# A change to a kernel

A Trainium2 kernel in raw Bass. Each change is traced through the code before it is run; then its result is given, and at the end why.

## The inputs

The reference program's inputs, by name, type and shape:

~~~text
x: float32 [3125, 64]
src: int32 [100000]
dst: int32 [100000]
edge_attr_16: float32 [100000, 16]
edge_attr_32: float32 [100000, 32]
edge_type_3: int32 [100000]
node_type_2: int32 [3125]
L0_gnn_W1: float32 [2, 64, 64]
L0_gnn_b1: float32 [2, 64]
L0_gnn_W2: float32 [2, 64, 64]
L0_gnn_b2: float32 [2, 64]
L0_gnn_W3: float32 [2, 64, 64]
L0_gnn_b3: float32 [2, 64]
L0_gnn_W4: float32 [2, 64, 64]
L0_gnn_b4: float32 [2, 64]
L0_gnn_W5: float32 [3, 16, 64]
L0_gnn_b5: float32 [3, 64]
L1_gnn_We: float32 [32, 64]
L1_gnn_be: float32 [64]
L1_gnn_Wm: float32 [64, 64]
L1_gnn_bm: float32 [64]
~~~

## The kernel

This version passes the check below. Parts that the changes do not touch are left out, as marked.

~~~python
import concourse.bass as bass
from concourse import mybir
from contextlib import ExitStack
N_NODES = 3125
N_EDGES = 100000
C = 64
F0, F1 = 16, 32
T_EDGE = 3
P = 128
NP = 125
NT = N_NODES // NP
CH = 512
TILES = CH // P
# ... lines 14 to 17 left out
ROWS = EP // ROW
# ... lines 19 to 24 left out
BOUNDS = (0, 6, 12, 18, 23, 25)
BATCH = 4
# ... lines 27 to 41 left out
PE_EDGES = 2 * P
# ... lines 43 to 50 left out
PICKED = sorted([*range(0, CHUNKS, 2), 13, 25, 37, 49, 61, 73, 85])
# ... lines 52 to 57 left out
def gnn_program(nc, t, out):
    f32, bf16, f16, i32 = mybir.dt.float32, mybir.dt.bfloat16, mybir.dt.float16, mybir.dt.int32
    ALU, ACT, AX = mybir.AluOpType, mybir.ActivationFunctionType, mybir.AxisListType
    ctx = ExitStack()
    with ctx:
        def sb(name, shape, dt=f32):
            return ctx.enter_context(nc.sbuf_tensor(name, shape, dt))
# ... lines 65 to 80 left out
        d_run0 = scratch("d_run0", [EP + 1, C])
        d_x1 = scratch("d_x1", [N_NODES, C])
        d_run1 = scratch("d_run1", [EP + 1, 2 * C])
        d_before = scratch("d_before", [C * HALF, 1])
        d_own = scratch("d_own", [C * HALF, 1])
        ident = sb("ident", [P, P])
        half_sum = sb("half_sum", [P, 2])
        type_of_row = sb("type_of_row", [P, 1])
        ones = sb("ones", [NP, P])
        zeros = sb("zeros", [P, 1792])
        merge = sb("merge", [P, 2, P])
        slot_i = sb("slot_i", [P, KT], i32)
        slot_of = sb("slot_of", [P, KT])
        pick_i = sb("pick_i", [P, NT], i32)
        pick_of = sb("pick_of", [NP, NT])
# ... lines 96 to 103 stand in the diff
        typed = [sb(f"typed{k}", [P, 2, NT, C]) for k in range(2)]
        x_typed = [b[0:C + 1, :, :, :].rearrange("p a i c -> p (a i c)")[:, 0:N_NODES]
                   for b in typed]
        x_sb = sb("x_sb", [NP, NT, C])
        H_all = sb("H", [P, NT, 4 * C])
        H = H_all[0:NP, :, :]
        node_i = sb("node_i", [P, NT], i32)
        node = sb("node", [NP, NT])
        keys = sb("keys", [NP, ROWS], i32)
        full_rows = sb("full_rows", [NP, NT])
        row_i = sb("row_i", [P, NT], i32)
        block1 = sb("block1", [P, NT * ROW])
        found_all = block1[:, :].bitcast(i32).rearrange("p (i k) -> p i k", i=NT)
        found = found_all[0:NP, :, :]
        ntype_all = sb("ntype_i", [NP, N_NODES], i32)
        ntype_i = ntype_all[0:C + 1, :]
        le = [sb(f"le{k}", [NP, ROWS], bf16) for k in range(4)]
        sign = [sb(f"sign{k}", [NP, ROWS], bf16) for k in range(2)]
# ... lines 122 to 159 left out
        feat = [sb(f"feat{s}", [P, CH]) for s in range(2)]
        featm = [sb(f"featm{s}", [P, CH]) for s in range(2)]
# ... lines 162 to 173 left out
        before, y, down, mexp = h3d, q2_sb, msg, run
# ... lines 175 to 191 left out
        slots, parts = ([zeros[:, :].bitcast(f16)[:, b * PAIR_EDGES:(b + 1) * PAIR_EDGES] for b in at]
                        for at in (range(SLOTS), range(SLOTS, SLOTS + 2)))
        hot = [b[0:NP, :].bitcast(bf16).rearrange("p (k e) -> p k e", k=KT) for b in (late_all, edge_lists)]
        table = [ntype_all[:, :].bitcast(bf16)[:, q * 2 * KT * C:(q + 1) * 2 * KT * C].rearrange("p (i c) -> p i c", c=C)
                 for q in range(3)]
        hot0 = hot
        both_parts = typed[0][0:NP, :, :, :].rearrange("p a i c -> p (a i c)").bitcast(bf16)
        table0 = [part.rearrange("p (i c) -> p i c", c=2 * C)
                  for part in (both_parts[:, 0:NT * 2 * C], both_parts[:, NT * 2 * C:2 * NT * 2 * C], ntype_all[:, :].bitcast(bf16)[:, 0:NT * 2 * C])]
        left0 = typed[1][0:NP, :, :, :].rearrange("p a i c -> p (a i c)").rearrange("p (i c) -> p i c", c=2 * C)
        H_by_table = H[:, :, C:3 * C].rearrange("p i (c w) -> p i w c", w=2)
        def by_table(ap):
            return ap.rearrange("p i (w c) -> p i w c", w=2)
        feat1 = feat + featm
        relu = relu + [prod[0][:, :]]
        own = [b[:, :, :].rearrange("p j c -> p (j c)") for b in inj]
# ... lines 208 to 215 stand in the diff
        std = sb("std", [NP, NT])
# ... lines 217 to 224 stand in the diff
        wide = [pb(f"wide{s}", 2 * CH) for s in range(2)]
        bank = [pb(f"bank{b}", CH) for b in range(4)]
        q_sum = [wide[0][:, s * CH:(s + 1) * CH] for s in range(2)]
        p_pick = [wide[1][:, s * CH:(s + 1) * CH] for s in range(2)]
        p_inj, p_num, p_prob, p_out0 = bank
        p_m, p_decay, p_out1 = bank[0:3], bank[3], wide[0]
        p_hot = [wide[1][:, s * CH:(s + 1) * CH] for s in range(2)]
        s_const, s_nodes, s_edges = sem("s_const"), sem("s_nodes"), sem("s_edges")
        s_w24, s_w31 = sem("s_w24"), sem("s_w31")
        s_wzero, s_weights, s_ones = sem("s_wzero"), sem("s_weights"), sem("s_ones")
        s_keys, s_iota, s_zeros = sem("s_keys"), sem("s_iota"), sem("s_zeros")
        s_half, s_signs = sem("s_half"), sem("s_signs")
        s_typed, s_proj, s_sel = sem("s_typed"), sem("s_proj"), sem("s_sel")
        s_h24, s_h3, s_rowlists, s_lists = sem("s_h24"), sem("s_h3"), sem("s_rowlists"), sem("s_lists")
        s_row_i, s_end, s_shift = sem("s_row_i"), sem("s_end"), sem("s_shift")
        s_first_i, s_last_i, s_injzero, s_inj = sem("s_first_i"), sem("s_last_i"), sem("s_injzero"), sem("s_inj")
        s_fix, s_fixed, s_mbcol, s_mbps, s_mb_i = sem("s_fix"), sem("s_fixed"), sem("s_mbcol"), sem("s_mbps"), sem("s_mb_i")
# ... lines 242 to 252 left out
        s_cut, s_square, s_squared, s_var, s_sqrt, s_x1, s_x1_out = (sem("s_cut"), sem("s_square"), sem("s_squared"),
# ... lines 254 to 268 left out
        s_feats, s_fT, s_fTsb, s_y = sem("s_feats"), sem("s_fT"), sem("s_fTsb"), sem("s_y")
# ... lines 270 to 272 left out
        def nodes_at(g):
            return slice(BOUNDS[g], BOUNDS[g + 1])
        def size(g):
            return BOUNDS[g + 1] - BOUNDS[g]
        def group_of(i):
            return sum(i >= b for b in BOUNDS[1:])
        def batches(g):
            return [(g, n, a, min(a + BATCH, size(g))) for n, a in enumerate(range(0, size(g), BATCH))]
# ... lines 281 to 291 left out
        def rows_of_unit(u):
            first, last = PICKED[2 * u:2 * u + 2][0], PICKED[2 * u:2 * u + 2][-1]
            rows = d_pick[first:last + 1:max(last - first, 1), :].rearrange("(o a) e -> o a e", o=1)
            return rows.to_broadcast([P, columns_of(u) // PE_EDGES, PE_EDGES])
# ... lines 296 to 308 left out
        def _(sp):
            sp.dma_start(keys[:, :], t["keys"].to_broadcast([NP, ROWS])).then_inc(s_keys, 16)
# ... lines 311 to 313 left out
            sp.dma_start(ntype_i[:, :], t["node_type"].to_broadcast([C + 1, N_NODES])).then_inc(s_nodes, 16)
# ... lines 315 to 321 left out
            sp.dma_start(mid_i[:, :], t["mid"].to_broadcast([NP, 2])).then_inc(s_edges, 16)
# ... lines 323 to 325 left out
            sp.dma_start(ident[:, :], t["ident"]).then_inc(s_const, 16)
# ... lines 327 to 340 left out
            for n, rows in enumerate((d_slot, d_part)):
                sp.dma_start(rows, slot_rows[:, n * PE_EDGES:(n + 1) * PE_EDGES]).then_inc(s_slots, 16)
            sp.wait_ge(s_ones, 3)
            sp.dma_start(d_run0[EP:EP + 1, :], zeros[0:1, 0:C]).then_inc(s_lists, 16)
            sp.dma_start(d_run1[EP:EP + 1, 0:C], ones[0:1, 0:C]).then_inc(s_lists, 16)
            sp.dma_start(d_run1[EP:EP + 1, C:2 * C], zeros[0:1, 0:C]).then_inc(s_lists, 16)
            of_node = d_h24.rearrange("(i p) c -> p i c", i=NT)
            sp.wait_ge(s_sel, NT)
            for a, b in ((0, WHOLE), (WHOLE, NP)):
                sp.dma_start(of_node[a:b], H[a:b, :, C:3 * C]).then_inc(s_h24, 16)
            sp.wait_ge(s_wzero, 2)
            for h in range(2):
                b = h * C
                sp.dma_start(w5[b:b + T_EDGE * F0, b:b + C], t["W5"].rearrange("t f h -> (t f) h")).then_inc(s_weights, 16)
                sp.dma_start(w5[b + T_EDGE * F0:b + T_EDGE * (F0 + 1), b:b + C], t["b5"]).then_inc(s_weights, 16)
# ... lines 356 to 362 stand in the diff
            for u in range(SLOTS):
                sp.dma_start(slots_of_unit(u), rows_of_unit(u)).then_inc(slots_in[u], 16)
            for z in range(ZEROS_NEXT, ZEROS):
                sp.dma_start(flat[z], zeros[:, :]).then_inc(s_injzero, 16)
            def load_features0(s, r, of_edge):
                wait(sp, masked[s], r)
                for h in range(2):
                    sp.dma_start(types[s][h * C:(h + 1) * C, :],
                                 d_type[:, bass.ds(of_edge[h], CH)].to_broadcast([C, CH])).then_inc(feat_in[s], 16)
                    sp.dma_start(feat[s][h * C:h * C + T_EDGE * F0, :],
                                 t["ea16x3T"][:, bass.ds(of_edge[h], CH)]).then_inc(feat_in[s], 16)
            def load_keep(s, r, of_edge):
                wait(sp, keep_copied[s], r)
                wait(sp, h3_ready[s], r)
                for h in range(2):
                    sp.dma_start(keep[s][h * C:(h + 1) * C, :],
                                 d_keep[:, bass.ds(of_edge[h], CH)].to_broadcast([C, CH])).then_inc(keep_in[s], 16)
# ... lines 380 to 383 left out
            def halves(c):
                return [c * CH, c * CH + HALF]
            sp.wait_ge(s_lists, 96)
            for c in range(2):
                load_features0(c, 0, halves(c))
                load_keep(c, 0, halves(c))
            sp.wait_ge(s_injzero, 16 * ZEROS)
            sp.dma_start(idx[:, RING:CHUNKS, :], all_idx[:, RING:CHUNKS, :]).then_inc(s_idx[1], 16)
            def load_pick(u):
                sp.wait_ge(hot_ready[0], last_piece(u - SLOTS) + 1)
                sp.dma_start(slots_of_unit(u), rows_of_unit(u)).then_inc(slots_in[u % SLOTS], 16)
            sp.wait_ge(s_fix_row, 1)
            sp.wait_ge(s_inj, 16 * NT)
            sp.dma_start(d_inj[1:2, :], fix[0:1, :]).then_inc(s_fixed, 16)
            sp.wait_ge(s_fixed, 16)
            for c in range(2):
                load_inj(c, 0, c * (2 * CH))
            sp.dma_start(x_sb[:, :, :], t["x"].rearrange("(p i) c -> p i c", i=NT)).then_inc(s_fixed, 16)
            for c in range(2, CHUNKS):
                s, r = c % 2, c // 2
                for u in range(SLOTS, UNITS):
                    if c == max(2, first_piece(u) - AHEAD_PIECES - 3):
                        load_pick(u)
                load_features0(s, r, halves(c))
                load_inj(s, r, c * (2 * CH))
                load_keep(s, r, halves(c))
            def load_slots(u):
                if u >= SLOTS:
                    sp.wait_ge(hot_ready[u % 2], hot_base[u % 2] + 2 * ((u - SLOTS) // 2 + 1))
                sp.dma_start(slots[u % SLOTS], d_slot[2 * u:2 * u + 2, :].rearrange("(o a) e -> o (a e)", o=1)
                             .to_broadcast([P, PAIR_EDGES])).then_inc(slots_in[u % SLOTS], 16)
            def load_parts(u):
                sp.wait_ge(own_ready[u % 2], copies0[u % 2] + u // 2)
                sp.dma_start(parts[u % 2], d_part[2 * u:2 * u + 2, :].rearrange("(o a) e -> o (a e)", o=1)
                             .to_broadcast([P, PAIR_EDGES])).then_inc(parts_in[u % 2], 16)
            for u in range(SLOTS):
# ... lines 420 to 424 left out
            sp.dma_start(cut0[:, :], d_run0[CUT_ROW:CUT_ROW + 1, :].to_broadcast([NP, C])).then_inc(s_cut, 16)
            def load_features1(c):
                if c >= FEATS1:
                    sp.wait_ge(z_ready[c % 2], (c - FEATS1) // 2 + 1)
                for h in range(2):
                    sp.dma_start(feat1[c % FEATS1][h * C:h * C + F1, :],
                                 t["ea32T"][:, bass.ds(halves(c)[h], CH)]).then_inc(feat1_in[c % FEATS1], 16)
            def load_pen(s, r, of_edge):
                sp.wait_ge(s_lists, 96)
                wait(sp, before_ready[s], r)
                for h in range(2):
                    sp.dma_start(keep[s][h * C:(h + 1) * C, :],
                                 d_pen[:, bass.ds(of_edge[h], CH)].to_broadcast([C, CH])).then_inc(keep_in[s], 16)
            sp.wait_ge(s_ones1, 1)
            for c in range(FEATS1):
# ... lines 440 to 445 stand in the diff
                    sp.dma_start(d_x1.rearrange("(p i) c -> p i c", i=NT)[a:b, nodes_at(g), :], x1[a:b, nodes_at(g), :]).then_inc(s_x1_out, 16)
            for c in range(CHUNKS):
                if c % 2 == 0 and c // 2 + SLOTS < PAIRS:
                    load_slots(c // 2 + SLOTS)
                if c % 2 == 0 and c // 2 + 2 < PAIRS:
                    load_parts(c // 2 + 2)
                if c + FEATS1 < CHUNKS:
                    load_features1(c + FEATS1)
                if c + 2 < CHUNKS:
                    load_pen(c % 2, c // 2 + 1, halves(c + 2))
            for s in range(2):
                sp.wait_ge(stored[s], 16 * 2 * EACH)
            sp.dma_start(cut1[:, :, :], d_run1[CUT_ROW:CUT_ROW + 1, :].rearrange("a (q c) -> a q c", q=2).to_broadcast([NP, 2, C])).then_inc(s_cut, 16)
            for g in range(GROUPS):
                sp.wait_ge(s_x1, GROUPS + g + 1)
                sp.dma_start(out.rearrange("(p i) c -> p i c", i=NT)[:, nodes_at(g), :], x1[:, nodes_at(g), :]).then_inc(s_x1_out, 16)
            sp.wait_ge(s_x1_out, 3 * 16 * GROUPS)
        @block.gpsimd
        def _(pool):
            pool.iota(node_i[:, :], pattern=[[1, NT]], base=0, channel_multiplier=NT).then_inc(s_iota, 1)
            pool.iota(lane_i[:, :], pattern=[[0, 1]], base=0, channel_multiplier=HALF).then_inc(s_iota, 1)
            pool.iota(slot_i[:, :], pattern=[[1, KT]], base=0, channel_multiplier=KT).then_inc(s_iota, 1)
            pool.iota(pick_i[:, :], pattern=[[NP, NT]], base=0, channel_multiplier=1).then_inc(s_iota, 1)
# ... lines 469 to 473 left out
            for s in range(2):
                pool.memset(feat[s][:, :], 1.0).then_inc(s_ones, 1)
# ... lines 476 to 480 left out
            def gather0(c):
# ... lines 482 to 487 left out
                for h in range(2):
                    for j in range(tiles_of(c)):
                        at = h * TILES + j
                        pool.indirect_dma_start(out=ring[c % RING][:, j, h, :], out_offset=None, in_=d_h24,
                                                in_offset=bass.IndirectOffsetOnAxis(ap=idx[:, c, at:at + 1], axis=0)).then_inc(got_rows[c % RING], 16)
            def gather1(c):
                if c >= RING1:
                    pool.wait_ge(z_ready[c % 2], (c - RING1) // 2 + 1)
                for h in range(2):
                    for j in range(PE_J):
                        at = h * TILES + j
                        pool.indirect_dma_start(out=rows1[c % RING1][:, j, h, :], out_offset=None, in_=d_x1,
                                                in_offset=bass.IndirectOffsetOnAxis(ap=idx[:, c, at:at + 1], axis=0)).then_inc(got_rows[c % RING1], 16)
# ... lines 501 to 534 left out
        def _(act):
            act.wait_ge(s_half, 1)
            act.wait_ge(s_keys, 16)
            for n, i in enumerate(range(NT_DVE, NT)):
                if n >= 2:
                    act.wait_ge(s_signs, n - 1)
                act.activation(sign[n % 2][:, :], keys[:, :], ACT.Sign, bias=node_half[:, i:i + 1],
                               accum_out=full_rows[:, i:i + 1]).then_inc(s_signs, 1)
            for i in range(NT):
                act.wait_ge(s_proj, i + 1)
                act.activation(H[:, i, C:3 * C], bank[i % 4][0:NP, 0:2 * C], ACT.Copy).then_inc(s_sel, 1)
            for i in range(NT):
                act.wait_ge(s_proj, NT + i + 1)
                act.activation(H[:, i, :].rearrange("p (q c) -> p q c", q=4)[:, 0::3, :],
                               bank[(NT + i) % 4][0:NP, 0:2 * C].rearrange("p (q c) -> p q c", q=2), ACT.Copy).then_inc(s_sel, 1)
            act.wait_ge(s_sel, 2 * NT)
            act.activation(by_table(table0[0]), H_by_table, ACT.Copy).then_inc(s_rounded, 1)
            act.wait_ge(s_left, 1)
            act.activation(table0[1], left0, ACT.Copy).then_inc(s_rounded, 1)
# ... lines 554 to 556 left out
            def widen(s, r, c):
                act.wait_ge(prob_ready[s], r + 1)
                wait(act, probT[s], r)
                act.activation(prob_wide[s][:, :, :, :], prob[s][:, :, :, :].to_broadcast([P, TILES, 2, C]),
                               ACT.Copy).then_inc(wide_ready[s], 1)
            def copy_keep(s, r, c):
                act.wait_ge(keep_in[s], 32 * (r + 1))
                wait(act, run_ready[s], r)
                act.activation(keep_late[s][:, :], keep[s][:, :], ACT.Copy).then_inc(keep_copied[s], 1)
            def copy_q2(s, r, c):
                act.wait_ge(q2_ready[s], r + 1)
                wait(act, msg_ready[s], r)
                act.activation(q2_sb[s][:, :], q_sum[s], ACT.Copy).then_inc(q2_copied[s], 1)
            def copy_picked(u):
# ... lines 571 to 575 left out
                for which in range(2):
                    for h in range(2):
                        ins = act.activation(to[h * C:(h + 1) * C, :, which, :], of[which * C:(which + 1) * C, :, h, :], ACT.Copy)
                ins.then_inc(own_ready[u % 2], 1)
            def store0(s, r, c):
                act.wait_ge(runT[s], r + 1)
                wait(act, stored[s], 16 * r)
                act.activation(stage0[s][:, :, :].rearrange("p j c -> p (j c)"), p_out0[:, :], ACT.Copy).then_inc(staged[s], 1)
                act.wait_ge(staged[s], r + 1)
                act.dma_start(d_run0[bass.ds(2 * CH * c, 2 * CH), :].rearrange("(p j h) c -> p j (h c)", j=TILES, h=2),
                              stage0[s][:, :, :]).then_inc(stored[s], 16)
            for u in range(PICK_LEAD):
                copy_picked(u)
            for c in range(CHUNKS - 2):
                for work, d in ((exponents, -1), (copy_keep, 0), (widen, -1), (copy_q2, 0)):
                    if chunk_of(c + d):
                        work(*chunk_of(c + d))
                for u in range(PICK_LEAD, UNITS):
                    if last_piece(u) == AHEAD_PIECES + c + 1:
                        copy_picked(u)
                if chunk_of(c - 2):
                    store0(*chunk_of(c - 2))
            for work, back in ((exponents, 3), (copy_keep, 2), (widen, 3), (copy_q2, 2), (store0, 4), (exponents, 2), (widen, 2),
                               (copy_keep, 1), (copy_q2, 1), (exponents, 1), (store0, 3), (widen, 1), (store0, 2), (store0, 1)):
# ... lines 600 to 605 stand in the diff
                else:
                    act.wait_ge(s_square, g + 1)
                    src = centred[:, at, :]
                act.activation(sq[:, at, :], src, ACT.Square).then_inc(s_squared, 1)
                act.wait_ge(s_var, first + g + 1)
                act.activation(std[:, at], var[:, at], ACT.Sqrt).then_inc(s_sqrt, 1)
            for g in range(GROUPS):
                square_and_root(g, 0)
            act.wait_ge(s_x1, GROUPS)
            act.activation(table[0][:, 0:NT, :], x1, ACT.Copy).then_inc(s_rounded, 1)
            act.wait_ge(s_left, 3)
            act.activation(table[1][:, 0:NT, :], across, ACT.Copy).then_inc(s_rounded, 1)
            def messages(s, r, c):
                act.wait_ge(z_ready[s], r + 1)
                if c >= 3:
# ... lines 621 to 640 left out
            def store1(s, r, c):
                act.wait_ge(stored[s], 16 * (EACH + r))
                for q in range(2):
                    act.wait_ge(runT[s], EACH + 2 * r + q + 1)
                    act.activation(stage1[s][:, :, :, q, :], p_out1[:, q * CH:(q + 1) * CH].rearrange("p (j h c) -> p j h c", j=TILES, h=2),
                                   ACT.Copy).then_inc(staged[s], 1)
                act.wait_ge(staged[s], EACH + 2 * r + 2)
                act.dma_start(d_run1[bass.ds(2 * CH * c, 2 * CH), :].rearrange("(p j h) c -> p (j h c)", j=TILES, h=2),
                              stage1[s][:, :, :, :, :].rearrange("p j h q c -> p (j h q c)")).then_inc(stored[s], 16)
            for c in range(-2, CHUNKS + 1):
                if 0 <= c < CHUNKS:
                    for work in (decays, store_max, decay):
                        work(*chunk_of(c))
                if c + 2 < CHUNKS:
                    messages(*chunk_of(c + 2))
                if c >= 1:
                    store1(*chunk_of(c - 1))
            act.wait_ge(s_dmx, 1)
            act.activation(wgt[:, :, :], dmx[:, :, :], ACT.Exp).then_inc(s_wgt, 1)
            for g in range(GROUPS):
                if g >= 2:
# ... lines 662 to 668 stand in the diff
            pe.wait_ge(s_w24, 32)
            for i in range(NT):
                if i * NP in (0, FIRST):
                    pe.wait_ge(s_typed, 4 if i else 2)
                if i >= 4:
                    pe.wait_ge(s_sel, i - 3)
                for k in range(2):
                    ins = pe.matmul(bank[i % 4][0:NP, 0:2 * C], x_typed[k][:, i * NP:(i + 1) * NP], w_nodes[:, k, C:3 * C],
                                    start=(k == 0), stop=(k == 1))
                ins.then_inc(s_proj, 1)
            pe.wait_ge(s_w31, 64)
            for i in range(NT):
                pe.wait_ge(s_sel, NT + i - 3)
                for k in range(2):
                    ins = pe.matmul(bank[(NT + i) % 4][0:NP, 0:2 * C], x_typed[k][:, i:N_NODES:NT],
# ... lines 684 to 688 left out
            pe.matmul(wide[0][0:NP, 0:1], shift, end[:, NT - 1:NT], start=True, stop=True).then_inc(s_shift, 1)
            pe.wait_ge(s_ones, 3)
            pe.wait_ge(s_mbcol, 1)
            pe.matmul(bank[2][:, 0:1], ones[:, :], mb_col[:, :], start=True, stop=True).then_inc(s_mbps, 1)
            for i in range(NT):
                ins = pe.matmul(bank[0][0:1, 0:C], mid_mask[:, i:i + 1], H[:, i, 3 * C:4 * C], start=(i == 0), stop=(i == NT - 1))
            ins.then_inc(s_h3, 1)
            pe.wait_ge(s_weights, 16 * 10)
            pe.wait_ge(s_mb_i, 1)
            def add_rows(s, c, which):
                rows = [ring[c % RING][:, j, :, :].rearrange("p h c -> p (h c)") for j in range(TILES)]
                for j in range(tiles_of(c)):
                    ins = pe.matmul(q_sum[s][:, j:CH:TILES], rows[j][:, which:4 * C:2], ident[:, :], is_transpose=True,
                                    start=False, stop=True, skip_group_check=True)
                if c in PICKED:
                    n = PICKED.index(c)
                    at = n % 2 * PE_EDGES + which * P
                    ins = pe.matmul(q_sum[s][:, PE_J:CH:TILES], ident[:, :], picked_sb[n // 2 % PICK_RING][:, at:at + P],
                                    start=False, stop=True, skip_group_check=True)
                return ins
            def pick0(p):
                pe.wait_ge(hot_ready[0], p + 1)
                for tile in range(*PIECES[p]):
# ... lines 712 to 715 left out
                    for n in range(3):
                        ins = pe.matmul(p_pick[s][:, 0:cols], table0[n][:, k, :], hot0[b][:, k - b * KT, 0:cols],
                                        start=(k == 0 and n == 0), stop=(k == NT - 1 and n == 2), skip_group_check=True)
                    if k in (KT - 1, NT - 1):
                        ins.then_inc(picked[b], 1)
            def project0(s, r, c):
                pe.wait_ge(masked[s], r + 1)
                wait(pe, q2_copied[s], r)
                pe.matmul(q_sum[s], w5[:, :], featm[s][:, :], start=True, stop=True)
# ... lines 725 to 729 left out
            def turn_inj(s, r, c):
# ... lines 731 to 733 left out
                for j in range(TILES):
                    ins = pe.matmul(p_inj[:, j:CH:TILES], inj[s][:, j, :], ident[:, :], is_transpose=True,
# ... lines 736 to 740 left out
            def numerator(s, r, c):
# ... lines 742 to 744 left out
                for j in range(TILES):
                    ins = pe.matmul(p_num[:, j * P:(j + 1) * P], prod[s][:, j:CH:TILES], ident[:, :], is_transpose=True,
                                    start=True, stop=True)
                ins.then_inc(num_ready[s], 1)
            def turn_prob(s, r, c):
# ... lines 750 to 752 left out
                for j in range(TILES):
                    ins = pe.matmul(p_prob[:, j:CH:TILES], prob_wide[s][:, j, :, :].rearrange("p h c -> p (h c)"), ident[:, :],
                                    is_transpose=True, start=True, stop=True)
                ins.then_inc(probT[s], 1)
            def turn_run(s, r, c):
# ... lines 758 to 760 left out
                for j in range(TILES):
                    ins = pe.matmul(p_out0[:, j * P:(j + 1) * P], run[s][:, j:CH:TILES], ident[:, :], is_transpose=True,
# ... lines 763 to 776 left out
            def project1(s, r, c):
# ... lines 778 to 782 left out
                for j in range(PE_J):
                    pe.matmul(p_m[c % 3][:, j:CH:TILES], rows1[c % RING1][:, j, :, :].rearrange("p h c -> p (h c)"), ident[:, :],
                              is_transpose=True, start=False, stop=True, skip_group_check=True)
                u = c // 2
                pe.wait_ge(own_ready[u % 2], copies0[u % 2] + u // 2 + 1)
                for h in range(2):
                    at = s * PE_EDGES + h * P
                    ins = pe.matmul(p_m[c % 3][:, PE_J:CH:TILES], merge[:, h, :], own[u % 2][:, at:at + P],
                                    start=False, stop=True, skip_group_check=True)
                ins.then_inc(z_ready[s], 1)
            def pick(u, half):
# ... lines 794 to 797 left out
                for k in range(half * KHALF, KT if half else KHALF):
                    for q in range(3):
                        ins = pe.matmul(p_hot[s], table[q][:, SPLIT * k:SPLIT * (k + 1), :].rearrange("p b c -> p (b c)"), hot[s][:, k, :],
                                        start=(k == 0 and q == 0), stop=(k == KT - 1 and q == 2), skip_group_check=True)
                if half:
                    ins.then_inc(picked[s], 1)
            def turn1(s, r, c):
                for q, (src, ready) in enumerate(((run_s[s], s_run[s]), (run_n[s], n_run[s]))):
# ... lines 806 to 808 left out
                    for j in range(TILES):
                        ins = pe.matmul(p_out1[:, q * CH + j * P:q * CH + (j + 1) * P], src[:, j:CH:TILES], ident[:, :],
                                        is_transpose=True, start=True, stop=True)
# ... lines 812 to 817 left out
                if u < PAIRS:
                    pick(u, half)
                if c >= CHUNKS - 4:
                    turn1(*chunk_of(c - 1))
                if c + 2 < CHUNKS:
                    project1(*chunk_of(c + 2))
                if 1 <= c < CHUNKS - 4:
                    turn1(*chunk_of(c - 1))
            pe.wait_ge(s_maxwide, 1)
            for b in range(2):
                ins = pe.matmul(bank[2][0:NP, b * C:(b + 1) * C], max_ab_wide[:, b, :], ident[0:C, 0:C],
                                start=True, stop=True)
            ins.then_inc(s_maxps, 1)
            for g in range(GROUPS):
                pe.wait_ge(s_feats, g + 1)
# ... lines 833 to 839 stand in the diff
                    pe.wait_ge(s_x1, GROUPS + g - 1)
# ... lines 841 to 849 stand in the diff
            linked = [0]
            def then(ins):
                linked[0] += 1
                ins.then_inc(s_vec, 1)
                dve.wait_ge(s_vec, linked[0])
            def nodes_of(ap):
                return ap.unsqueeze(2).to_broadcast([NP, ap.shape[1], C])
            def channels_of(ap, tiles=NT):
                return ap.unsqueeze(1).to_broadcast([NP, tiles, C])
            def edge_row(edge):
                then(dve.tensor_scalar(in_row[:, :], edge[:, :], float(HALF), float(1 - 2 * HALF), ALU.is_ge, ALU.mult))
                then(dve.scalar_tensor_tensor(tmp_n[:, :], edge[:, :], 2.0, in_row[:, :], ALU.mult, ALU.add))
            dve.memset(zeros[:, :], 0.0).then_inc(s_zeros, 1)
            dve.wait_ge(s_iota, 4)
            dve.tensor_copy(lane[:, :], lane_i[:, :])
# ... lines 865 to 878 left out
            then(dve.tensor_tensor(w24[:, :, :, 0], w24[:, :, :, 0], w24[:, :, :, 1], ALU.subtract))
# ... lines 880 to 894 left out
            then(dve.tensor_tensor(dst_step[:, :], prev_i[:, :], dst_i[:, :], ALU.subtract))
# ... lines 896 to 921 left out
            then(dve.tensor_copy(shift[:, 1:NP], ident[0:NP, 0:NP - 1]))
# ... lines 923 to 936 left out
            dve.tensor_reduce(mb_col[:, :], tmp_n[:, :], AX.X, ALU.add).then_inc(s_mbcol, 1)
            dve.wait_ge(s_mbcol, 1)
            dve.wait_ge(s_shift, 1)
            then(dve.tensor_copy(start[:, 0:1], wide[0][0:NP, 0:1]))
# ... lines 941 to 948 left out
            dve.tensor_copy(fix[0:1, :], bank[0][0:1, 0:C]).then_inc(s_fix_row, 1)
            dve.wait_ge(s_mbps, 1)
            dve.tensor_scalar(cross_i[:, :], bank[2][:, 0:1], 2.0, 1.0, ALU.mult, ALU.add)
            dve.tensor_tensor(mb_i[:, :], bank[2][0:C, 0:1], lane[:, :], ALU.add).then_inc(s_mb_i, 1)
# ... lines 953 to 960 left out
            for h in range(2):
                for b in range(SPLIT):
                    at = slice(b * C, (b + 1) * C)
                    then(dve.tensor_copy(merge[at, h, h * C:(h + 1) * C], ident[at, at]))
            dve.wait_ge(s_rounded, 1)
            dve.tensor_tensor(by_table(left0), H_by_table, by_table(table0[0]), ALU.subtract).then_inc(s_left, 1)
            dve.wait_ge(s_rounded, 2)
            dve.tensor_tensor(table0[2], left0, table0[1], ALU.subtract).then_inc(s_left, 1)
# ... lines 969 to 978 left out
            def score_parts(s, r, c):
                dve.wait_ge(num_ready[s], r + 1)
                dve.tensor_reduce(score[s][:, :, :, :].rearrange("p j h a -> p (j h a)"), p_num[:, :].rearrange("p (e c) -> p e c", c=C),
                                  AX.X, ALU.add).then_inc(score_ready[s], 1)
                dve.wait_ge(score_ready[s], r + 1)
                dve.tensor_reduce(top[s][:, :, :], score[s][:, :, :, :], AX.X, ALU.max).then_inc(softmax_step[s], 1)
                dve.wait_ge(softmax_step[s], 3 * r + 1)
                wait(dve, exps_ready[s], r)
                dve.tensor_tensor(diff[s][:, :, :, :], score[s][:, :, :, :], top[s][:, :, :].unsqueeze(3), ALU.subtract).then_inc(diff_ready[s], 1)
            def mask(s, r, c):
                dve.wait_ge(feat_in[s], 16 * 4 * (r + 1))
                wait(dve, q4_ready[s], r)
                dve.scalar_tensor_tensor(featm[s][:, :], types[s][:, :], type_of_row[:, :], feat[s][:, :],
# ... lines 992 to 1004 left out
            def probabilities(s, r, c):
                dve.wait_ge(exps_ready[s], r + 1)
                dve.tensor_reduce(total[s][:, :, :], expo[s][:, :, :, :], AX.X, ALU.add).then_inc(softmax_step[s], 1)
# ... lines 1008 to 1020 left out
                wait(dve, runT[s], r)
                dve.tensor_tensor_scan(run[s][:, :], keep_late[s][:, :], p_prob[:, :], run[1 - s][:, CH - 1:CH],
                                       ALU.mult, ALU.add).then_inc(run_ready[s], 1)
            for p in range(AHEAD_PIECES + 1):
                one_hot0(p)
            for c in range(-1, CHUNKS - 2):
                for work, d in ((expand, 0), (products, 0), (mask, 1), (score_parts, -1), (message_sums, -2), (probabilities, -1)):
                    if chunk_of(c + d):
                        work(*chunk_of(c + d))
                if AHEAD_PIECES + c + 2 < len(PIECES):
                    one_hot0(AHEAD_PIECES + c + 2)
            for work, back in ((score_parts, 3), (mask, 1), (expand, 2), (products, 2), (probabilities, 3), (message_sums, 4),
                               (score_parts, 2), (expand, 1), (probabilities, 2), (message_sums, 3), (products, 1),
                               (message_sums, 2), (score_parts, 1), (probabilities, 1), (message_sums, 1)):
                work(*chunk_of(CHUNKS - back))
# ... lines 1036 to 1042 stand in the diff
                return dve.tensor_tensor(x1[:, at, :], src, nodes_of(rstd[:, at]), ALU.mult)
            def layer_norm(src, g):
                at = nodes_at(g)
                then(dve.tensor_reduce(mean[:, at], src, AX.X, ALU.add))
                then(dve.tensor_scalar(mean[:, at], mean[:, at], 1.0 / C, None, ALU.mult))
                dve.tensor_tensor(centred[:, at, :], src, nodes_of(mean[:, at]), ALU.subtract).then_inc(s_square, 1)
                return normalise(centred[:, at, :], g, 0)
            for s in range(2):
                dve.memset(feat[s][:, :], 1.0)
                dve.memset(featm[s][:, :], 1.0)
                dve.memset(run_s[s][:, :], 0.0)
                dve.memset(run_n[s][:, :], 0.0)
                then(dve.memset(before[s][:, :], 0.0))
            def one_hot(u, half):
                s = u % 2
                if half == 0:
                    dve.wait_ge(slots_in[u % SLOTS], slots0[u % SLOTS] + 16 * (u // SLOTS + 1))
                    dve.wait_ge(picked[s], UNITS + u // 2)
                for k in range(half * KHALF, KT if half else KHALF):
                    ins = dve.tensor_scalar(hot[s][:, k, :], slots[u % SLOTS][0:NP, :], slot_of[0:NP, k:k + 1], None, ALU.is_equal)
                ins.then_inc(hot_ready[s], 1)
            def of_part(u):
                s = u % 2
                dve.wait_ge(parts_in[s], 16 * (u // 2 + 1))
                dve.wait_ge(picked[s], UNITS + u // 2 + 1)
                wait(dve, z_ready[1], u - 1)
                dve.scalar_tensor_tensor(own[s], parts[s], half_sum[:, 1:2], p_hot[s], ALU.is_equal, ALU.mult).then_inc(own_ready[s], 1)
            for q in range(3):
                then(dve.memset(table[q][:, NT:, :], 0.0))
            for u in range(2):
                for half in range(2):
                    one_hot(u, half)
            dve.wait_ge(s_sel, 2 * NT)
            dve.wait_ge(s_fixed, 32)
            then(dve.tensor_tensor(acc[:, :, :], x_sb[:, :, :], H[:, :, 0:C], ALU.add))
            dve.wait_ge(s_cut, 16)
            then(dve.tensor_tensor(across, channels_of(cut0[:, :]), nodes_of(cross[:, :]), ALU.mult))
            dve.tensor_tensor(acc[:, :, :], acc[:, :, :], across, ALU.add).then_inc(s_ones1, 1)
            dve.wait_ge(s_ones1, 1)
            for g in range(GROUPS):
                at = nodes_at(g)
                dve.wait_ge(s_got[g], 2 * 16 * size(g))
                then(dve.tensor_tensor(acc[:, at, :], acc[:, at, :], got0[:, at, :], ALU.add))
                layer_norm(acc[:, at, :], g).then_inc(s_x1, 1)
            dve.wait_ge(s_x1, GROUPS)
            dve.wait_ge(s_rounded, 3)
            dve.tensor_tensor(across, x1, table[0][:, 0:NT, :], ALU.subtract).then_inc(s_left, 1)
            dve.wait_ge(s_rounded, 4)
            dve.tensor_tensor(table[2][:, 0:NT, :], across, table[1][:, 0:NT, :], ALU.subtract).then_inc(s_left, 1)
            def maxima(s, r, c):
                dve.wait_ge(relu_ready[s], r + 1)
                wait(dve, max_out[s], 32 * r)
# ... lines 1095 to 1106 left out
                dve.tensor_tensor(y[s][:, :], p_m[c % 3][:, :], before[s][:, :], ALU.subtract).then_inc(y_ready[s], 1)
# ... lines 1108 to 1112 left out
            def sums(s, r, c):
                first = c == 0
                dve.wait_ge(decay_ready[s], r + 1)
                dve.wait_ge(runT[s], EACH + 2 * r)
                if not first:
                    dve.wait_ge(s_run[1 - s], r + s)
                dve.tensor_tensor_scan(run_s[s][:, :], p_decay[:, :], expm[s][:, :], run_s[1 - s][:, CH - 1:CH],
                                       ALU.mult, ALU.add).then_inc(s_run[s], 1)
                dve.wait_ge(mexp_ready[s], r + 1)
                if not first:
                    dve.wait_ge(n_run[1 - s], r + s)
                dve.tensor_tensor_scan(run_n[s][:, :], p_decay[:, :], mexp[s][:, :], run_n[1 - s][:, CH - 1:CH],
                                       ALU.mult, ALU.add).then_inc(n_run[s], 1)
            for c in range(-2, CHUNKS + 1):
                if 0 <= c < CHUNKS:
                    maxima(*chunk_of(c))
                if c % 2 == 0 and (c + 2) // 2 < PAIRS:
                    of_part((c + 2) // 2)
                if c >= 1:
                    summands(*chunk_of(c - 1))
                u, half = (c + 6) // 2, c % 2
                if u < PAIRS:
# ... lines 1135 to 1146 stand in the diff
            dve.tensor_copy(max_ab_wide[:, :, :], max_ab[:, 0:2].unsqueeze(2).to_broadcast([C, 2, NP])).then_inc(s_maxwide, 1)
            dve.wait_ge(s_maxps, 1)
            then(dve.tensor_copy(mx[:, :, :], bank[2][0:NP, 0:2 * C].rearrange("p (q c) -> p q c", q=2)))
# ... lines 1150 to 1165 stand in the diff
                at = nodes_at(g)
# ... lines 1167 to 1173 stand in the diff
            for g in range(GROUPS):
                features_of(g)
                if g >= 1:
                    normalised(g - 1)
            normalised(GROUPS - 1)
def kernel(x, src, dst, edge_attr_16, edge_attr_32, edge_type_3, node_type_2,
           L0_gnn_W1, L0_gnn_b1, L0_gnn_W2, L0_gnn_b2, L0_gnn_W3, L0_gnn_b3, L0_gnn_W4, L0_gnn_b4,
           L0_gnn_W5, L0_gnn_b5, L1_gnn_We, L1_gnn_be, L1_gnn_Wm, L1_gnn_bm):
    import numpy as np
    import concourse.bacc as bacc
    from concourse.bass_utils import run_bass_kernel_spmd as run
    def padded(a, value):
        return np.concatenate([np.asarray(a), np.full(EP - N_EDGES, value, np.int32)])
    def features(a):
        a = np.asarray(a).T
# ... lines 1189 to 1193 left out
    arrays = {
# ... lines 1195 to 1208 left out
        "Wm": L1_gnn_Wm, "bm": np.asarray(L1_gnn_bm).reshape(1, C),
        "ident": np.eye(P, dtype=np.float32),
# ... lines 1211 to 1222 left out
~~~

## The check

Each version is built for the chip and then run in the instruction-level simulator with its race detector on. The run must end, and the outputs must be finite and agree with the reference within bounds. A version can fail by a data race, a semaphore race, a deadlock, NaN or inf, wrong values, a read of memory that it has not written, or a refusal by the build. The simulator fills memory that was never written with NaN and refuses most reads of bytes that still belong to an earlier tile.

## Change 1, to the kernel above

~~~diff
--- before.py
+++ after.py
@@ -96,8 +96,8 @@
         w_nodes = sb("w_nodes", [C + 1, 2, 4 * C])
         w5 = sb("w5", [P, P])
         we = sb("we", [P, P])
-        wm = sb("wm", [C + 1, C])
-        wm_mean = sb("wm_mean", [C + 1, 1])
+        wm = sb("wm", [P, C])
+        wm_mean = sb("wm_mean", [C, 1])
         late_all = sb("late", [NP, KT * PAIR_EDGES // 2])
         late = late_all[:, 0:NT * 2 * C].rearrange("p (i q c) -> p i q c", q=2, c=C)
         xT = late[0:C + 1, :, :, :].rearrange("p i q c -> p (i q c)")[:, 0:N_NODES]
@@ -208,8 +208,10 @@
         acc, x1 = (typed[0][0:NP, a, :, :] for a in range(2))
         got0_all = typed[1][:, 0, :, :]
         got0, across = got0_all[0:NP, :, :], typed[1][0:NP, 1, :, :]
-        x1_centred = across
         sq, centred = H[:, :, 2 * C:3 * C], H[:, :, 3 * C:4 * C]
+        stacked = H[:, :, 2 * C:4 * C]
+        sum1, x1_centred = H[:, :, 2 * C:3 * C], H[:, :, 3 * C:4 * C]
+        squares = (sq, across)
         cut0 = sb("cut0", [NP, C])
         mean = sb("mean", [NP, NT])
         var = sb("var", [NP, NT])
@@ -217,8 +219,8 @@
         rstd = sb("rstd", [NP, NT])
         got1 = H[:, :, 0:2 * C].rearrange("p i (q c) -> p i q c", q=2)
         cut1, mx, dmx, wgt = (b[:, :].bitcast(f32)[:, 0:2 * C].rearrange("p (q c) -> p q c", q=2) for b in le)
-        mm = sign[0][:, :].bitcast(f32)[:, 0:C]
-        featsT = [[b[0:C + 1, 0:BATCH * NP] for b in pair] for pair in (feat, featm)]
+        mm, bm_wide = (b[:, :].bitcast(f32)[:, 0:C] for b in sign)
+        featsT = [[b[:, 0:BATCH * NP] for b in pair] for pair in (feat, featm)]
         cross_all = prod[1][:, 0:2 * C]
         cross_sums = cross_all[0:NP, :].rearrange("p (q c) -> p q c", q=2)
         base = typed[1][0:NP, 0, :, :]
@@ -356,7 +358,7 @@
                 sp.dma_start(we[b:b + F1, b:b + C], t["We"]).then_inc(s_weights, 16)
                 sp.dma_start(we[b + F1:b + F1 + 1, b:b + C], t["be"]).then_inc(s_weights, 16)
             sp.dma_start(wm[0:C, :], t["Wm"]).then_inc(s_weights, 16)
-            sp.dma_start(wm[C:C + 1, :], t["bm"]).then_inc(s_weights, 16)
+            sp.dma_start(wm[C:P, :], t["ident"][C:P, C:P]).then_inc(s_weights, 16)
             for z in range(ZEROS_EARLY, ZEROS_NEXT):
                 sp.dma_start(flat[z], zeros[:, :]).then_inc(s_injzero, 16)
             sp.wait_ge(s_slots, 48)
@@ -440,6 +442,7 @@
                 load_features1(c)
             for c in range(2):
                 load_pen(c, 0, halves(c))
+            sp.dma_start(bm_wide, t["bm"].to_broadcast([NP, C])).then_inc(s_cut, 16)
             for g in range(GROUPS):
                 sp.wait_ge(s_x1, g + 1)
                 for a, b in ((0, WHOLE), (WHOLE, NP)):
@@ -600,6 +603,7 @@
                 work(*chunk_of(CHUNKS - back))
             def square_and_root(g, first):
                 at = nodes_at(g)
+                sq = squares[first > 0]
                 if first:
                     act.wait_ge(s_y, g + 1)
                     src = wide[g % 2][0:NP, 0:size(g) * C].rearrange("p (i c) -> p i c", c=C)
@@ -662,7 +666,7 @@
                     act.wait_ge(s_y, g - 1)
                 for _, n, a, b in batches(g):
                     act.wait_ge(s_fT, batches_to[g] + n + 1)
-                    act.activation(featsT[g % 2][n][0:C, 0:(b - a) * NP], bank[n][0:C, 0:(b - a) * NP], ACT.Copy).then_inc(s_fTsb, 1)
+                    act.activation(featsT[g % 2][n][:, 0:(b - a) * NP], bank[n][:, 0:(b - a) * NP], ACT.Copy).then_inc(s_fTsb, 1)
                 square_and_root(g, GROUPS)
         @block.tensor
         def _(pe):
@@ -833,7 +837,7 @@
                 for _, n, a, b in batches(g):
                     wait(pe, s_fTsb, batches_to[g])
                     for k in range(a, b):
-                        ins = pe.matmul(bank[n][0:C, (k - a) * NP:(k - a + 1) * NP], acc[:, BOUNDS[g] + k, :], ident[0:NP, 0:NP], is_transpose=True,
+                        ins = pe.matmul(bank[n][:, (k - a) * NP:(k - a + 1) * NP], stacked[:, BOUNDS[g] + k, :], ident[0:NP, 0:NP], is_transpose=True,
                                         start=True, stop=True)
                     ins.then_inc(s_fT, 1)
                 if g >= 2:
@@ -841,9 +845,8 @@
                 for _, n, a, b in batches(g):
                     pe.wait_ge(s_fTsb, batches_to[g] + n + 1)
                     for k in range(a, b):
-                        pe.matmul(wide[g % 2][0:NP, k * C:(k + 1) * C], ident[0:NP, 0:NP], x1_centred[:, BOUNDS[g] + k, :], start=True, stop=True)
                         ins = pe.matmul(wide[g % 2][0:NP, k * C:(k + 1) * C], featsT[g % 2][n][:, (k - a) * NP:(k - a + 1) * NP], wm[:, :],
-                                        start=False, stop=True, skip_group_check=True)
+                                        start=True, stop=True)
                 ins.then_inc(s_y, 1)
         @block.vector
         def _(dve):
@@ -1036,7 +1039,7 @@
             def normalise(src, g, first):
                 at = nodes_at(g)
                 dve.wait_ge(s_squared, first + g + 1)
-                then(dve.tensor_reduce(var[:, at], sq[:, at, :], AX.X, ALU.add))
+                then(dve.tensor_reduce(var[:, at], squares[first > 0][:, at, :], AX.X, ALU.add))
                 dve.tensor_scalar(var[:, at], var[:, at], 1.0 / C, LN_EPS, ALU.mult, ALU.add).then_inc(s_var, 1)
                 dve.wait_ge(s_sqrt, first + g + 1)
                 then(dve.reciprocal(rstd[:, at], std[:, at]))
@@ -1135,12 +1138,14 @@
                     one_hot(u, half)
                 if c >= 1:
                     sums(*chunk_of(c - 1))
-            then(dve.tensor_reduce(wm_mean[:, :], wm[:, :], AX.X, ALU.add))
+            then(dve.tensor_reduce(wm_mean[:, :], wm[0:C, :], AX.X, ALU.add))
             then(dve.tensor_scalar(wm_mean[:, :], wm_mean[:, :], 1.0 / C, None, ALU.mult))
-            then(dve.tensor_scalar(wm[:, :], wm[:, :], wm_mean[:, :], None, ALU.subtract))
-            then(dve.tensor_reduce(mean[:, :], x1, AX.X, ALU.add))
+            then(dve.tensor_scalar(wm[0:C, :], wm[0:C, :], wm_mean[:, :], None, ALU.subtract))
+            dve.wait_ge(s_cut, 32)
+            then(dve.tensor_tensor(x1_centred, x1, channels_of(bm_wide), ALU.add))
+            then(dve.tensor_reduce(mean[:, :], x1_centred, AX.X, ALU.add))
             then(dve.tensor_scalar(mean[:, :], mean[:, :], 1.0 / C, None, ALU.mult))
-            then(dve.tensor_tensor(x1_centred, x1, nodes_of(mean[:, :]), ALU.subtract))
+            then(dve.tensor_tensor(x1_centred, x1_centred, nodes_of(mean[:, :]), ALU.subtract))
             dve.wait_ge(s_mb, 32)
             then(dve.tensor_tensor(max_ab[:, 0:1], before[1][0:C, CH - 1:CH], p_m[(CHUNKS - 1) % 3][0:C, CH - 1:CH], ALU.max))
             then(dve.tensor_tensor(max_ab[:, 1:2], max_ab[:, 1:2], max_ab[:, 2:3], ALU.max))
@@ -1150,16 +1155,13 @@
             then(dve.tensor_tensor(mm[:, :], mx[:, 0, :], mx[:, 1, :], ALU.max))
             dve.tensor_tensor(dmx[:, :, :], mx[:, :, :], mm[:, :].unsqueeze(1).to_broadcast([NP, 2, C]), ALU.subtract).then_inc(s_dmx, 1)
             dve.wait_ge(s_wgt, 1)
-            dve.wait_ge(s_cut, 32)
+            dve.wait_ge(s_cut, 48)
             dve.wait_ge(s_fix, 16)
             dve.tensor_tensor(cut1[:, :, :], cut1[:, :, :], wgt[:, 0:1, :].to_broadcast([NP, 2, C]), ALU.mult)
             then(dve.tensor_tensor(cross_sums, cross_sums, wgt[:, 1:2, :].to_broadcast([NP, 2, C]), ALU.mult))
             then(dve.tensor_tensor(cross_sums, cross_sums, cut1[:, :, :], ALU.add))
             then(dve.reciprocal(mm[:, :], cross_sums[:, 0, :]))
             then(dve.tensor_tensor(mm[:, :], mm[:, :], cross_sums[:, 1, :], ALU.mult))
-            for n in range(2):
-                dve.memset(feat[n][C:C + 1, :], 1.0)
-                then(dve.memset(featm[n][C:C + 1, :], 1.0))
             then(dve.tensor_tensor(base, channels_of(mm[:, :]), nodes_of(cross[:, :]), ALU.mult))
             then(dve.tensor_tensor(base, base, x1, ALU.add))
             def features_of(g):
@@ -1167,7 +1169,7 @@
                 dve.wait_ge(s_got[g], 3 * 16 * size(g))
                 then(dve.reciprocal(acc[:, at, :], got1[:, at, 0, :]))
                 then(dve.tensor_tensor(acc[:, at, :], got1[:, at, 1, :], acc[:, at, :], ALU.mult))
-                dve.tensor_tensor(acc[:, at, :], base[:, at, :], acc[:, at, :], ALU.add).then_inc(s_feats, 1)
+                dve.tensor_tensor(sum1[:, at, :], base[:, at, :], acc[:, at, :], ALU.add).then_inc(s_feats, 1)
             def normalised(g):
                 dve.wait_ge(s_y, g + 1)
                 normalise(wide[g % 2][0:NP, 0:size(g) * C].rearrange("p (i c) -> p i c", c=C), g, GROUPS).then_inc(s_x1, 1)
~~~

### Trace

1. The hunks in order.
- `wm` grows to [128, C] and `wm_mean` shrinks to [C, 1].
- Layer-1 names move. `x1_centred` goes from `across` to H columns 3C:4C, `sum1` is H columns 2C:3C, `stacked` is 2C:4C, and `squares` is (`sq`, `across`).
- `bm_wide` is a view of `sign[1]`, and `featsT` now covers all 128 partitions.
- The last `s_weights` DMA brings a 64x64 block of the identity into `wm[C:P]` instead of `bm`.
- SP gains a DMA into `bm_wide` that increments `s_cut` by 16, before the `d_x1` stores.
- ACT's Square writes `squares[first > 0]`, and the copy into `featsT` takes whole banks.
- PE transposes `stacked`, then runs one K=128 matmul where there were two.
- DVE reads the new squares buffer, centres only `wm[0:C]`, waits `s_cut` for 32, and builds `x1_centred` from x1 + bm. Its later `s_cut` wait becomes 48, the ones-row memsets go, and `sum1` takes the final add.

2. Do the weights come out right? `wm[0:C, :]` receives Wm, and `wm[C:P, :]` receives `t["ident"][C:P, C:P]`, the 64x64 identity. All 128 rows are written. The `s_weights` count stays 4 + 4 + 2 = 10, which PE waits for as `16 * 10`.
DVE computes the mean over rows 0:C and subtracts it there, with operands [64, C] and [64, 1], both at partition 0. The product is sum1 @ centred Wm + x1_centred, with bm folded in before centring. That equals the old centred sum, because the mean of x1 + bm is the sum of the two means.

3. Are the PE shapes legal? `stacked[:, i, :]` is [125, 128], contiguous in the node row. Its transpose is [128, 125]. Groups have sizes 6, 6, 6, 5, 2, so a batch holds at most 4 tiles: 500 fp32 columns of a 512-column bank. At most two batches occur, so banks 0 and 1 are used. `featsT` is [128, 500] of a [128, 512] tile. The second matmul has K=128, M=125, N=64, and 6*64 = 384 columns of `wide`. With one `start=True, stop=True` matmul per 64-column slice nothing accumulates, so clearing the bits of the bank costs no data.

4. Can the upper rows of `featsT` or of banks 0 and 1 still be in use? The last reads of `feat1` are PE's `project1` matmuls. ACT writes `featsT` after `s_fT`, raised by later PE transposes, and the Trainium skill's tensor engine page says matmuls complete in program order. The DVE reads of `p_m` precede `s_feats`, for which PE waits. The removed memsets only supplied a ones row that has gone, and their `s_vec` waits belong to `then`, which counts itself.

5. H columns 3C:4C hold `centred` of layer 0. ACT's Square reads them, and DVE passed `s_squared` for every group before layer 1. DVE then writes `x1_centred` through `then`. PE reads it after `s_feats`, raised by a DVE instruction that follows those waits. `sum1` overwrites `sq`, whose last reader is DVE's own reduce, also inside `then`. Group g's `sum1` is written only for `nodes_at(g)`, and PE reads only those nodes. Every byte of `stacked` has a writer before its read.

6. Does ACT's layer-1 Square into `across` hit a reader? `across` was last read by ACT for `table[1]` and by DVE for `table[2]`. The Square waits for `s_y`, which follows `s_feats` from DVE and PE's `pick` over the tables. Layer 1's `base` sits in slot 0 of `typed[1]` and `across` in slot 1, so they are disjoint.

7. Is `bm_wide` free when SP writes it? `sign[1]` is used at the very start by ACT and DVE on the printed lines. SP passes `sp.wait_ge(s_ones1, 1)` first, and DVE raises that far later. The view of 64 fp32 needs 256 bytes, as `mm` already takes from its twin. Uses in left-out lines cannot be checked.

8. Now the counts of `s_cut`. Increments: `cut0` 16, `bm_wide` 16, `cut1` 16, all issued by SP. Waits on DVE: 16, 32, 48.
First wait, 16: can `bm_wide` help meet it? SP issues `bm_wide` only after `s_ones1`, raised by DVE after `dve.wait_ge(s_cut, 16)`. Only `cut0` can meet it.
Last wait, 48: the sum of all three, so unambiguous.

9. Middle wait, 32, before `tensor_tensor(x1_centred, x1, channels_of(bm_wide), ALU.add)`. It is meant to mean that `bm_wide` has landed. Can `cut1` supply the 16 instead? SP issues `cut1` after `sp.wait_ge(stored[s], 16 * 2 * EACH)` for both s. Those stores come from ACT's `store1`, fed by PE's `turn1` and DVE's `sums` of the last chunks, and all of that is DVE work ahead of the 32 wait. So `cut1` may be in flight while DVE stands at 32.
Does anything before `cut1` wait for `bm_wide`? The printed SP waits between the two are on `s_x1`, `hot_ready`, `own_ready`, `z_ready`, `s_lists`, `before_ready` and `stored`; none counts `bm_wide`. The only wait that sees its completion is DVE's 32 itself, and SP does not wait for anything after that before issuing `cut1`.

10. Does sharing the SP queue order the two completions? No: the Trainium skill's DMA page says completion is not FIFO per issuing engine, and that two DMAs in flight on one semaphore can fill each other's count. So 16 from `cut0` and 16 from `cut1` could meet DVE's wait in place of the 16 of `bm_wide`. In time, `bm_wide` is issued a whole layer earlier, so the simulated values would very likely be right. The fault is in the order, which a race detector looks at, and it holds on every schedule.

11. Do other intermediate DMA waits in the printed code leave this open? `s_fixed` is separated by `sp.wait_ge(s_fixed, 16)`, `keep_in` by `keep_copied`, `feat_in` by `masked`, and `parts_in` by `own_ready`. Before the change, `cut0` and `cut1` were separated by the `s_ones1` chain. The wait for 32 is the odd one out.

12. Weighing: arithmetic, shapes, PSUM and buffer reuse close. The wait for 32 on `s_cut` can be met by either `bm_wide` or `cut1`, with nothing ordering them. A semaphore race is forecast as the first failure. The remaining chance of a pass is that the detector takes the early issue on the same queue as order.

Verdict before the run: it fails with a semaphore race (chance of passing: 20 in 100).

### Result

The version failed with a semaphore race.

~~~text
SemaphoreRace: SP (I-2153) increments semaphore 192:s_cut from 32 to 48 and is not ordered after DVE (I-28262)'s wait for it >= 32, which can be met by SP (I-1285) (incremented it to 32) and also by this update: on hardware the wait may pass after either.
~~~

## Trying a fix

Step 9 found it: SP (I-2153) is the `cut1` load, SP (I-1285) is the `bm_wide` load, and DVE (I-28262) is the wait of 32 on 192:s_cut. SP must see 32 before it issues `cut1`; DVE's wait can then stay.

~~~diff
--- before.py
+++ after.py
@@ -459,4 +459,5 @@
             for s in range(2):
                 sp.wait_ge(stored[s], 16 * 2 * EACH)
+            sp.wait_ge(s_cut, 32)
             sp.dma_start(cut1[:, :, :], d_run1[CUT_ROW:CUT_ROW + 1, :].rearrange("a (q c) -> a q c", q=2).to_broadcast([NP, 2, C])).then_inc(s_cut, 16)
             for g in range(GROUPS):
~~~

SP passes the new wait only when `cut0` and `bm_wide` have both landed, so the increment from 32 to 48 is ordered after the increments that DVE's wait counts. No count changes. Neither earlier load depends on anything behind the new wait, so it adds no deadlock. The remaining risk is a second fault that the race hid, in the left-out uses of `sign[1]`, `feat` or the H columns; the printed uses close. Chance of passing: 88 in 100.

The patched version passed the check.

The run confirms that holding `cut1` behind 32 on `s_cut` removes the race, and that the race hid no second fault that the check finds; the patched version was not run on a chip. The patch cures the fault, since DVE's 32 can now only mean that `cut0` and `bm_wide` have landed. It gives up only the freedom to issue `cut1` before `bm_wide` has landed. The existing semaphore `s_fixed`, if its waits stay unambiguous, would also do for `bm_wide`, with DVE's last wait on `s_cut` back at 32.

## Why change 1 failed

An increment that a wait does not count is safe when it is ordered after that wait, or after the increments that the wait counted. The message states the test that the version failed; the Trainium skill's DMA page gives the hardware ground.

In the first kernel DVE's wait for 16 came before `s_ones1`, which SP awaits ahead of `cut1`.

The trace in hindsight. Step 9 decided it, and step 10 rightly denied that the shared queue orders completions.

Step 7 overstates: "used at the very start by ACT and DVE on the printed lines". The printed start shows only ACT touching `sign[1]`; any early DVE use would be in left-out lines. Its clearance still holds for ACT, because DVE waits `s_sel` at `2 * NT` before raising `s_ones1`. Step 4 rested partly on left-out lines of `project1`. Two phrases are loose. Step 1's copy that "takes whole banks" takes all 128 partitions but at most 500 of the 512 columns. Step 9's "only wait that sees its completion" passes over DVE's wait for 48, which also counts `bm_wide`; that wait comes later still, so the argument stands.

The ambiguity of the wait for 32 ahead of the read of `bm_wide` is closed in the patched version, because `cut1` can no longer supply part of the 32. The failing result settles step 12's doubt: same-queue issue did not count as order.

To carry over. When a DMA is added to a semaphore that others already increment, check each wait below the final total: every increment that the wait does not count must be ordered after that wait, or after the increments that it counts. For a later DMA, holding its issue behind either one does this; an earlier issue on the same queue does not order completions.
